# A change to a kernel

A Trainium2 kernel in Tile. Each change is traced through the code before it is run; then its result is given, and at the end why.

## The inputs

From the reference program:

~~~python
kernel_name = 'mk_conv_preact_d2_conv_nchw8_5b6c1f'
def setup_inputs(seed: int = 0):
    np.random.seed(seed)
    _w = jnp.asarray
    def _rec_inputs():
        import jax
        import jax.numpy as jnp
        _gk = jax.random.key(seed)
        x = 0.4999 + 0.2886 * jax.random.normal(jax.random.fold_in(_gk, 1), (32, 8, 256, 256), jnp.float32)
        return x
    x = _rec_inputs()
    def _L0_conv_setup():
        import jax, jax.numpy as jnp
        import numpy as np
        B, C_IN, C_OUT, HID, H, W = (32, 8, 8, 128, 256, 256)
        R, EPS, BETA, STEPS = (3.9, 0.3, 0.15, 15)
        GATE_HID = 8
        def _conv(x, w, b=None, groups=1):
            kh, kw = (w.shape[-2], w.shape[-1])
            y = jax.lax.conv_general_dilated(x, w, window_strides=(1, 1), padding=[(kh // 2, kh // 2), (kw // 2, kw // 2)], dimension_numbers=('NCHW', 'OIHW', 'NCHW'), feature_group_count=groups)
            if b is not None:
                y = y + b[None, :, None, None]
            return y
        key = jax.random.key(seed)
        ks = jax.random.split(key, 10)
        x = jax.random.uniform(ks[0], (B, C_IN, H, W), dtype=jnp.float32)
        K_raw = jnp.abs(jax.random.uniform(ks[1], (C_OUT, 1, 3, 3), dtype=jnp.float32))
        K_local = K_raw / K_raw.sum(axis=(-1, -2), keepdims=True)
        s = 0.05
        Wp = jax.random.normal(ks[2], (HID, C_IN, 3, 3), dtype=jnp.float32) * s
        bp = jax.random.normal(ks[3], (HID,), dtype=jnp.float32) * s
        Wu = jax.random.normal(ks[4], (C_OUT, HID, 1, 1), dtype=jnp.float32) * s
        bu = jax.random.normal(ks[5], (C_OUT,), dtype=jnp.float32) * s
        gate_in = C_IN + 2 * C_OUT
        Wg1 = jax.random.normal(ks[6], (GATE_HID, gate_in, 3, 3), dtype=jnp.float32) * s
        bg1 = jax.random.normal(ks[7], (GATE_HID,), dtype=jnp.float32) * s
        Wg2 = jax.random.normal(ks[8], (C_OUT, GATE_HID, 1, 1), dtype=jnp.float32) * s
        bg2 = jax.random.normal(ks[9], (C_OUT,), dtype=jnp.float32) * s
        return dict(x=x, K_local=K_local, Wp=Wp, bp=bp, Wu=Wu, bu=bu, Wg1=Wg1, bg1=bg1, Wg2=Wg2, bg2=bg2)
    _L0_conv_all = _L0_conv_setup()
    _L0_conv_in = {k: v for k, v in _L0_conv_all.items() if k in ('K_local', 'Wp', 'bp', 'Wu', 'bu', 'Wg1', 'bg1', 'Wg2', 'bg2', )}
    del _L0_conv_all
    def _L1_conv_setup():
        import jax
        import jax.numpy as jnp
        from jax import lax
        import numpy as np
        MAX_Q = 127.0
        def _quantize(v, scale):
            return jnp.clip(jnp.round(v * scale), -MAX_Q, MAX_Q)
        key = jax.random.key(seed)
        kx, kw, kb = jax.random.split(key, 3)
        x = jax.random.normal(kx, (32, 8, 384, 384), dtype=jnp.float32)
        weight = jax.random.normal(kw, (8, 8, 3, 3), dtype=jnp.float32) * 0.1
        bias = jax.random.normal(kb, (8,), dtype=jnp.float32) * 0.01
        return {'x': x, 'weight': weight, 'bias': bias}
    _L1_conv_all = _L1_conv_setup()
    _L1_conv_in = {k: v for k, v in _L1_conv_all.items() if k in ('weight', 'bias', )}
    del _L1_conv_all
    return {
        "x": x,
        "L0_conv_K_local": _L0_conv_in["K_local"],
        "L0_conv_Wp": _L0_conv_in["Wp"],
        "L0_conv_bp": _L0_conv_in["bp"],
        "L0_conv_Wu": _L0_conv_in["Wu"],
        "L0_conv_bu": _L0_conv_in["bu"],
        "L0_conv_Wg1": _L0_conv_in["Wg1"],
        "L0_conv_bg1": _L0_conv_in["bg1"],
        "L0_conv_Wg2": _L0_conv_in["Wg2"],
        "L0_conv_bg2": _L0_conv_in["bg2"],
        "L1_conv_weight": _L1_conv_in["weight"],
        "L1_conv_bias": _L1_conv_in["bias"],
    }
~~~

## The kernel

This version passes the check below. Parts that the changes do not touch are left out, as marked.

~~~python
from contextlib import ExitStack
import numpy as np
import concourse.bass as bass
import concourse.tile as tile
from concourse import mybir
from concourse._compat import with_exitstack
F32 = mybir.dt.float32
BF16 = mybir.dt.bfloat16
F32R = mybir.dt.float32r
AF = mybir.ActivationFunctionType
ALU = mybir.AluOpType
AX = mybir.AxisListType
DRAM = bass.MemoryType.DRAM
PSUM = bass.MemoryType.PSUM
P = 128
C = 8
H = W = 256
HID = 128
R_CML, EPS_CML, BETA, STEPS = 3.9, 0.3, 0.15, 15
GN_EPS = 1e-5
MAX_Q = 127.0
ROUND = 1.5 * 2.0**23
NB = 19
STEP = 14
PW = W + 2
PROWS = 268
ROW = 2 * C * PW
R4 = 32
NT = 9
TSTEP = 28
NJ = W // 4
GB = 4
NBUF = 3 * GB
FLOOR = -1.0e12
K_M, K_A, K_B, K_MASK, K_JUNK, K_GRP = 0, 384, 512, 640, 644, 646
K_COLS = 650
def _constants():
# ... lines 38 to 42 left out
    same = (c[:, None] // 2) == (c[None, :] // 2)
# ... lines 44 to 54 left out
    for g in range(4):
        k[:, K_GRP + g] = c // 2 == g
    return k
def _patches(kl):
    q, r = np.arange(P) // R4, 2 * (np.arange(P) % 16) + np.arange(P) // 16 % 2
    dq, ky = q[:, None] - q[None, :], r[:, None] - r[None, :] + 1
    upper = (q >= 2)[:, None] & np.ones((P, P), bool)
    kxs = [dq + 2, dq, np.where(upper, dq - 2, dq + 4)]
    out, centre = np.zeros((P, kl.shape[0], 3, P), np.float32), np.zeros((P, 3, P), np.float32)
    for i, kx in enumerate(kxs):
        ok = (kx >= 0) & (kx <= 2) & (ky >= 0) & (ky <= 2)
        for c in range(kl.shape[0]):
            out[:, c, i, :] = np.where(ok, kl[c][ky.clip(0, 2), kx.clip(0, 2)], 0.0)
        centre[:, i, :] = (kx == 1) & (ky == 1)
    return out, centre
@with_exitstack
def kernel_body(
# ... lines 72 to 85 left out
):
    nc = tc.nc
    B = x.shape[0]
    V, S, G, T = nc.vector, nc.scalar, nc.gpsimd, nc.tensor
    def dram_ap(t, offset, dims):
        return bass.AP(t.tensor, t.offset + offset, dims)
    cp = ctx.enter_context(tc.tile_pool(name="const", bufs=1))
    dp = ctx.enter_context(tc.tile_pool(name="scratch", bufs=1, space=DRAM))
    masks = cp.tile([P, 4], F32, name="masks")
    sel_a = cp.tile([P, P], F32, name="sel_a")
    sel_b = cp.tile([P, P], F32, name="sel_b")
    avg = cp.tile([P, P], F32, name="avg")
    mhalf = cp.tile([P, 4], F32, name="mhalf")
    lw = cp.tile([P, C, 3, P], F32, name="lw")
    junk = cp.tile([P, 2], F32, name="junk")
    grp = cp.tile([P, 4], F32, name="grp")
    mean_x = cp.tile([P, B, 4], F32, name="mean_x")
    rstd_x = cp.tile([P, B, 4], F32, name="rstd_x")
    gw = cp.tile([P, 9, P], F32, name="gw")
    gw2 = cp.tile([P, P], F32, name="gw2")
    qw = cp.tile([P, 3, P], BF16, name="qw")
    wp_hi = cp.tile([P, 3, HID], F32R, name="wp_hi")
    wp_lo = cp.tile([P, 3, HID], F32R, name="wp_lo")
    wu_z = cp.tile([HID, 56], F32, name="wu_z")
    bp_sb = cp.tile([P, 1], F32, name="bp_sb")
    bv = cp.tile([P, 4], F32, name="bv")
    sw = cp.tile([P, 1], F32, name="sw")
    mean_y = cp.tile([P, B], F32, name="mean_y")
    rstd_y = cp.tile([P, B], F32, name="rstd_y")
    dev_y = cp.tile([P, B], F32, name="dev_y")
    zt = cp.tile([P, 64], F32, name="zt")
    xp_s = [dp.tile([PROWS, 2, C, PW], F32, name=f"xp_s{i}") for i in range(NBUF)]
    xq_s = [dp.tile([C, H, 4, NJ], F32, name=f"xq_s{i}") for i in range(NBUF)]
    cm_s = [dp.tile([PROWS, C, W], F32, name=f"cm_s{i}") for i in range(NBUF)]
    nc_s = [dp.tile([PROWS, C, W], F32, name=f"nc_s{i}") for i in range(NBUF)]
    y_s = [dp.tile([PROWS, C, W], F32, name=f"y_s{b}") for b in range(B)]
    with tc.tile_pool(name="prep", bufs=1) as pp, tc.tile_pool(name="prep2", bufs=2) as pp2:
        kt = pp.tile([P, K_COLS], F32, name="kt")
        nc.sync.dma_start(kt, konst)
        nc.sync.dma_start(lw, kloc)
        kc = pp.tile([P, 3, P], F32, name="kc")
        nc.sync.dma_start(kc, kcen)
        g1 = pp.tile([P, 216], F32, name="g1")
        nc.sync.dma_start(g1, wg1)
        g2 = pp.tile([P, C], F32, name="g2")
        nc.sync.dma_start(g2, wg2)
        wl = pp.tile([P, 72], F32, name="wl")
        nc.sync.dma_start(wl, w1)
        wp32 = pp.tile([P, 3, HID], F32, name="wp32")
# ... lines 135 to 146 left out
        ):
            k = 64 if w == W else 43
            for row, m in ((0, 1), (257, 5), (262, 5), (267, 1)):
                borders.append(
                    (
                        dram_ap(t, row * n * w, [[w, m * n], [k, w // k], [1, k]]),
                        zt[: m * n, :k].unsqueeze(1).to_broadcast([m * n, w // k, k]),
                    )
                )
        for _ in range(4 * GB):
            nc.scalar.dma_start(*borders.pop(0))
        V.tensor_copy(masks, kt[:, K_MASK : K_MASK + 4])
        V.tensor_copy(junk, kt[:, K_JUNK : K_JUNK + 2])
        V.tensor_copy(grp, kt[:, K_GRP : K_GRP + 4])
        V.tensor_copy(sel_a, kt[:, K_A : K_A + P])
# ... lines 162 to 164 left out
        lin = -R_CML * (1.0 - BETA)
        V.tensor_scalar(kc, kc, lin * (1.0 - EPS_CML), None, ALU.mult)
        for c in range(C):
            V.scalar_tensor_tensor(lw[:, c], lw[:, c], lin * EPS_CML, kc, ALU.mult, ALU.add)
        def blocks(dst, src, off):
            for dy in range(3):
                t = kt[:, K_M + dy * P : K_M + (dy + 1) * P].rearrange("p (r o) -> p r o", o=C)
                w = src[:, off(dy) : off(dy) + C].unsqueeze(1).to_broadcast([P, 16, C])
                if dy == 0:
                    V.tensor_tensor(dst.rearrange("p (r o) -> p r o", o=C), t, w, ALU.mult)
                else:
                    tmp = pp2.tile([P, P], F32, name="tmp", tag="tmp")
                    V.tensor_tensor(tmp.rearrange("p (r o) -> p r o", o=C), t, w, ALU.mult)
                    V.tensor_tensor(dst, dst, tmp, ALU.add)
        for s in range(3):
            for dx in range(3):
                blocks(gw[:, s * 3 + dx, :], g1, lambda dy: ((s * 3 + dy) * 3 + dx) * C)
        V.tensor_tensor(
            gw2.rearrange("p (r o) -> p r o", o=C),
            kt[:, K_M + P : K_M + 2 * P].rearrange("p (r o) -> p r o", o=C),
            g2.unsqueeze(1).to_broadcast([P, 16, C]),
            ALU.mult,
        )
        wmax = pp.tile([P, 1], F32, name="wmax")
        V.tensor_reduce(wmax, wl, AX.X, ALU.max, apply_absolute_value=True)
        wall = pp.tile([P, 1], F32, name="wall")
        G.partition_all_reduce(wall, wmax, P, bass.bass_isa.ReduceOp.max)
        V.reciprocal(sw, wall)
        V.tensor_scalar(sw, sw, MAX_Q, None, ALU.mult)
        V.tensor_scalar(wl, wl, sw, None, ALU.mult)
        V.tensor_scalar(wl, wl, ROUND, ROUND, ALU.add, ALU.subtract)
        V.tensor_scalar(wl, wl, MAX_Q, -MAX_Q, ALU.min, ALU.max)
        for dx in range(3):
            t32 = pp2.tile([P, P], F32, name="t32", tag="t32")
            blocks(t32, wl, lambda dy: (dy * 3 + dx) * C)
            V.tensor_copy(qw[:, dx, :], t32)
    with ExitStack() as one:
        one.enter_context(tc.manual_schedule(engines={mybir.EngineType.PE}))
        pool = lambda name, bufs, **kw: one.enter_context(
            tc.tile_pool(name=name, bufs=bufs, reuse_waits="tile", **kw)
        )
        hp, xp, sp2, gp, bp2 = pool("hp", 12), pool("xp", 4), pool("sp2", 1), pool("gp", 3), pool("bp2", 2)
        st, imp, wk, wk1, np_ = pool("st", 2), pool("imp", 3), pool("wk", 2), pool("wk1", 2), pool("np", 1)
        ps_c, ps_a = pool("ps_c", 6, space=PSUM), pool("ps_a", 2, space=PSUM)
        fixed = lambda shape, name, dt=F32: np_.tile(shape, dt, name=name)
        hi, lo = fixed([P, 2, 2, PW], "hi", F32R), fixed([P, 2, 2, PW], "lo", F32R)
# ... lines 211 to 219 left out
        TU = 2 * NT
        m_a = [fixed([P, TU, NJ + 2], f"m_a{i}") for i in range(2)]
        m_b = [fixed([P, TU, NJ + 1], f"m_b{i}") for i in range(2)]
        d_a = [fixed([P, TU, NJ], f"d_a{i}") for i in range(4)]
        d_b = [fixed([P, TU, NJ + 1], f"d_b{i}") for i in range(4)]
        for t in m_a:
            G.memset(t[:, :, 0], 0.0)
            G.memset(t[:, :, NJ + 1], 0.0)
        for t in d_b:
            G.memset(t[:, :, 0], 0.0)
            G.memset(t[:, :, NJ], 0.0)
        def normalise(jobs):
            def begin(b, gs):
                xrs = []
                for g in gs:
                    xr = xp.tile([P, 2, 2, W], F32, name="xr", tag="xr")
                    nc.sync.dma_start(
                        xr.rearrange("p c h w -> p (c h) w"),
                        dram_ap(x, (b * C + 2 * g) * H * W, [[W, P], [P * W, 4], [1, W]]),
                    )
                    xrs.append(xr)
                return b, gs, xrs
            def take(b, gs, xrs):
                mv = st.tile([P, 2, 2], F32, name="mv", tag="mv")
                stats = st.tile([P, 2, 2, 6], F32, name="stats", tag="stats")
                for i, xr in enumerate(xrs):
                    for j in range(2):
                        V.bn_stats(stats[:, i, j, :], xr[:, j].rearrange("p h w -> p (h w)"))
                    V.bn_aggr(mv[:, i, :], stats[:, i].rearrange("p j s -> p (j s)"))
                return b, gs, xrs, mv
            def scale(b, gs, xrs, mv):
                n = len(gs)
                m = mean_x[:, b, gs[0] : gs[0] + n]
                pm = ps_c.tile([P, 512], F32, name="pm", tag="pt")
                T.matmul(pm[:, 0:n], avg, mv[:, :n, 0], start=True, stop=True)
                V.tensor_copy(m, pm[:, 0:n])
                e = st.tile([P, 2], F32, name="e", tag="e")[:, :n]
                V.tensor_tensor(e, mv[:, :n, 0], m, ALU.subtract)
                V.tensor_tensor(e, e, e, ALU.mult)
                V.tensor_tensor(e, e, mv[:, :n, 1], ALU.add)
                return e
            def stores(b, g, xq):
                for h in range(2):
# ... lines 263 to 266 left out
                for h in range(2):
                    for j, src in enumerate((hi, lo)):
                        nc.sync.dma_start(
                            dram_ap(
# ... lines 271 to 273 left out
                            ),
                            src.bitcast(F32)[:, :, h, :],
                        )
                ready.add((b, g))
            def end(b, gs, xrs, e):
                n = len(gs)
                pv = ps_c.tile([P, 512], F32, name="pv", tag="pt")
                T.matmul(pv[:, 0:n], avg, e, start=True, stop=True)
                rstd = rstd_x[:, b, gs[0] : gs[0] + n]
                V.tensor_scalar(rstd, pv[:, 0:n], GN_EPS, None, ALU.add)
                G.tensor_tensor(rstd, rstd, mhalf[:, 0:n], ALU.pow)
                for g, xr in zip(gs, xrs):
                    flat = xr.rearrange("p c h w -> p (c h w)")
                    V.tensor_scalar(
                        flat, flat, mean_x[:, b, g : g + 1], rstd_x[:, b, g : g + 1],
                        ALU.subtract, ALU.mult,
                    )
                    xq = sp2.tile([P, 2, 2, 4, NJ], F32, name="xq", tag="xq")
                    S.activation(
                        xq.rearrange("p c h q j -> p (c h) q j"),
                        xr.rearrange("p c h (j q) -> p (c h) q j", q=4),
                        AF.Copy,
                    )
                    inner = lambda t: t[:, :, :, 1 : 1 + W]
                    V.tensor_copy(inner(hi), xr)
                    G.tensor_tensor(inner(lo), xr, inner(hi).bitcast(F32), ALU.subtract)
                    yield 0.5
                    stores(b, g, xq)
                    yield 0.5
            ahead = None
            for job in [*jobs, None]:
                now = begin(*job) if job else None
                yield 0.5
                if ahead:
                    e = scale(*ahead)
                    yield 1.0
                    yield from end(*ahead[:3], e)
                ahead = take(*now) if job else None
                yield 0.5
        NG = B // GB
        ready = set()
        def lattice(g):
            def load(u):
                c, out, dmas = u % C, [], []
                assert all((u // C * GB + i, c // 2) in ready for i in range(GB))
                for s in range(2):
                    i = (2 * u + s) % 4
                    da, db = d_a[i], d_b[i]
                    for k in range(2):
                        src = xq_s[((u // C) * GB + 2 * s + k) % NBUF]
                        ts = slice(NT * k, NT * k + NT)
                        for i in range(8):
                            q, odd = divmod(i, 2)
                            dims = [[2 * W, 16], [TSTEP * W, NT], [1, NJ]]
                            dmas.append(
                                (
                                    da[16 * i : 16 * i + 16, ts, :],
                                    dram_ap(src, (c * H + odd) * W + q * NJ, dims),
                                )
                            )
                    dmas.append((db[R4:, :, 0:NJ], da[: P - R4, :, :]))
                    dmas.append((db[:R4, :, 1 : 1 + NJ], da[P - R4 :, :, :]))
                    out.append((da, db))
                return out, dmas
            def begin(ds, ts):
                (da, _), (_, db) = ds
                V.scalar_tensor_tensor(
                    m_a[0][:, ts, 1 : 1 + NJ], da[:, ts, :], 1.0, da[:, ts, :], ALU.subtract, ALU.mult
                )
                V.scalar_tensor_tensor(m_b[1][:, ts, :], db[:, ts, :], 1.0, db[:, ts, :], ALU.subtract, ALU.mult)
                for t in (*ds[0], *ds[1]):
                    S.activation(t[:, ts, :], t[:, ts, :], AF.Copy, scale=BETA)
            def store(b, c, fmt, t, k):
                dmas = []
                for q in range(4):
                    o = 1 if fmt == "b" and q == 0 else 0
                    phase = (q if fmt == "a" else (q + 3) % 4) * NJ
                    for odd in range(2):
                        part = R4 * q + 16 * odd
                        dst = dram_ap(
                            cm_s[b % NBUF],
                            ((3 + odd) * C + c) * W + phase,
                            [[2 * C * W, 14], [TSTEP * C * W, NT], [1, NJ]],
                        )
                        dmas.append((dst, t[part + 1 : part + 15, NT * k : NT * k + NT, o : o + NJ]))
                qs = ((0, 4, 0, 0),) if fmt == "a" else ((0, 1, 3, 1), (1, 4, 0, 0))
                for i, row, tile_ in ((0, 0, 0), (15, H - 2, NT - 1)):
                    for q0, q1, phase, o in qs:
                        dst = dram_ap(
                            cm_s[b % NBUF],
                            ((1 + row) * C + c) * W + phase * NJ,
                            [[NJ, q1 - q0], [C * W, 2], [1, NJ]],
                        )
                        dmas.append(
                            (dst, t[R4 * q0 + i : R4 * q1 : 16, NT * k + tile_, o : o + NJ])
                        )
                return dmas
            def background(n):
                for _ in range(min(n, len(later))):
                    nc.sync.dma_start(*later.pop(0))
                    n -= 1
                    issued[0] += 1
                if g == 0 and units.keys() - {0}:
                    for _ in range(min(n, len(borders))):
                        nc.sync.dma_start(*borders.pop(0))
            def exchange(t, k):
                above, below = slice(NT * k, NT * k + NT - 1), slice(NT * k + 1, NT * k + NT)
                nc.sync.dma_start(t[0::16, below, :], t[14::16, above, :])
                nc.sync.dma_start(t[15::16, above, :], t[1::16, below, :])
            tiles = [slice(6 * i, 6 * i + 6) for i in range(3)]
            if g == 0:
                units[0], dmas = load(0)
                for d in dmas:
                    nc.sync.dma_start(*d)
                for ts in tiles:
                    begin(units[0], ts)
            for c in range(C):
                u = g * C + c
                ds = units[u]
                for step in range(STEPS):
                    if step == 7 and u + 1 < NG * C:
                        units[u + 1], dmas = load(u + 1)
                        later.extend(dmas)
                    if step == STEPS - 1:
                        background(len(later))
                    for i, ts in enumerate(tiles):
                        jobs = []
                        for s in range(2):
                            a2b = (step + s) % 2 == 0
                            n = NJ + 1 if a2b else NJ
                            pt = ps_c.tile([P, 512], F32, name="pt", tag="pt")
                            jobs.append((s, a2b, n, pt[:, : 6 * n].rearrange("p (t j) -> p t j", j=n)))
                        for part in range(3):
                            for s, a2b, n, pt in jobs:
                                own = m_a[s][:, ts, 1 : 2 + NJ] if a2b else m_b[s][:, ts, 0:NJ]
                                beside = m_a[s][:, ts, 0 : 1 + NJ] if a2b else m_b[s][:, ts, 1 : 1 + NJ]
                                low = a2b == (part != 1)
                                half = slice(0, 64) if low else slice(64, P)
                                k = 2 if part == 2 else 0 if a2b else 1
                                T.matmul(
                                    pt[half], lw[:, c, k, half], beside if part == 2 else own,
                                    start=part < 2, stop=part > 0,
                                )
                        for s, a2b, n, pt in jobs:
                            gt = gp.tile([P, 6 * (NJ + 1)], F32, name="gt", tag="gt")
                            gt = gt[:, : 6 * n].rearrange("p (t j) -> p t j", j=n)
                            d = ds[s][1 if a2b else 0]
                            V.scalar_tensor_tensor(gt, pt, FLOOR, d[:, ts, :], ALU.max, ALU.add)
                            if step == STEPS - 1:
                                V.tensor_scalar(d[:, ts, :], gt, 0.0001, 1.0 - 0.0001, ALU.max, ALU.min)
                                continue
                            to = m_b[s][:, ts, :] if a2b else m_a[s][:, ts, 1 : 1 + NJ]
                            V.scalar_tensor_tensor(to, gt, 1.0, gt, ALU.subtract, ALU.mult)
                            if a2b:
                                edge = m_b[s][:, ts, 0 : NJ + 1 : NJ]
                                G.tensor_tensor(
                                    edge, edge, junk.unsqueeze(1).to_broadcast([P, 6, 2]), ALU.mult
                                )
                        for s, a2b, n, pt in jobs:
                            for k in range(2):
                                if i != k + 1:
                                    continue
                                if step == STEPS - 1:
                                    b = g * GB + 2 * s + k
                                    later.extend(store(b, c, "b" if a2b else "a", ds[s][1 if a2b else 0], k))
                                elif not a2b:
                                    exchange(m_a[s], k)
                        if step == STEPS - 1 and u + 1 in units:
                            begin(units[u + 1], ts)
                        background(3)
                    yield 5.91
            stored[g] = issued[0] + len(later)
            if g == NG - 1:
                background(len(later))
        ROWS = ((2, 4, 10, 12, 3, 5, 11, 13), (1, 6, 8, 14, 7, 9))
        FIRST, LAST = (2, 4, 10, 12), (1, 7, 9, 14)
        RUNS = (
            (((2, 4, 0),), ((10, 4, 0),)),
            (((6, 2, 0), (1, 1, 2)), ((8, 2, 0), (14, 1, 2))),
        )
        def rows(b, p, part):
            im = imp.tile([P, 2, 4, PW], F32R, name="im", tag="im")
            if p == 9:
                for q in range(2):
                    nc.sync.dma_start(
                        im.bitcast(F32)[64 * q : 64 * q + 48, 0, :2, :],
                        dram_ap(xp_s[b % NBUF], (252 + 2 * q) * ROW, [[PW, 48], [ROW, 2], [1, PW]]),
                    )
                return im
            for q, runs in enumerate(RUNS[part]):
                for first, n, at in runs:
                    for k in range(2):
                        nc.sync.dma_start(
                            im.bitcast(F32)[64 * q : 64 * q + 48, k, at : at + n, :],
                            dram_ap(
                                xp_s[b % NBUF],
                                (28 * p + STEP * k + first - 1) * ROW,
                                [[PW, 48], [ROW, n], [1, PW]],
                            ),
                        )
            return im
        loaded = {}
        def nca(b):
            def hidden(pair):
                phs = [ps_c.tile([P, 512], F32, name="ph", tag="pt") for _ in pair]
                n = pair[0].shape[1] * W
                for dx in range(3):
                    for w in (wp_hi, wp_lo):
                        for i, (ph, rhs) in enumerate(zip(phs, pair)):
                            T.matmul(
                                ph[:, :n].rearrange("p (h w) -> p h w", w=W),
                                w[64 * i : 64 * i + 48, dx, :],
                                rhs[:, :, dx : dx + W],
                                start=(dx == 0 and w is wp_hi),
                                stop=(dx == 2 and w is wp_lo),
                            )
                hs = []
                for ph in phs:
                    h = hp.tile([P, 512], F32, name="h", tag="h")
                    S.activation(h[:, :n], ph[:, :n], AF.Relu, bias=bp_sb)
                    hs.append(h)
                return hs
            def place(acc, rr, h, cols, first, last):
                g, i = rr // 4, rr % 4
                T.matmul(
                    acc[32 * g : 32 * g + 32, :cols], wu_z[:, 24 - 8 * i : 56 - 8 * i], h,
                    start=first, stop=last,
                )
            def products(acc, part, hs):
                for rr in ROWS[part]:
                    place(acc, rr, hs[rr], 512, rr in FIRST, rr in LAST)
            pend = done = None
            def drain():
                acc, p, part, hs = pend
                products(acc, part, hs)
                if part == 1:
                    o = wk.tile([P, 2, W], F32, name="nca", tag="nca", bufs=3)
                    S.activation(
                        o, acc.rearrange("p (k w) -> p k w", w=W), AF.Sigmoid, bias=bv[:, 2:3]
                    )
                    return (
                        dram_ap(
                            nc_s[b % NBUF],
# ... lines 517 to 522 left out
            for p in range(9):
                for part in range(2):
                    im = ahead
                    ahead = rows(b, p + part, 1 - part)
                    hs = {}
                    for i in range(4 - part):
                        two = hidden([im[64 * q : 64 * q + 48, :, i, :] for q in range(2)])
                        for q, runs in enumerate(RUNS[part]):
                            first, n, at = runs[0] if i < runs[0][1] else runs[1]
                            hs[first + i - at] = two[q]
                        if i == 1 and pend:
                            if done:
# ... lines 535 to 537 left out
                            yield 4.8
                        elif i == 1 or i == 3 - part:
                            yield 1.4 * (i % 2 + 1)
                    if part == 0:
                        acc = ps_a.tile([P, 512], F32, name="acc", tag="acc")
                    pend = (acc, p, part, hs)
            im = ahead
            if all((b + 1, g) in ready for g in range(4)):
# ... lines 546 to 552 left out
            acc = ps_a.tile([P, 512], F32, name="acc", tag="acc")
# ... lines 554 to 556 left out
            o = wk.tile([P, 2, W], F32, name="nca", tag="nca", bufs=3)
# ... lines 558 to 560 left out
        def scales(b):
            sc = st.tile([P, 4], F32, name="sc", tag="sc")
            pick = st.tile([P, 4], F32, name="pick", tag="pick")
            for i, t in enumerate((mean_x, rstd_x)):
                V.tensor_tensor(pick, t[:, b, :], grp, ALU.mult)
                V.tensor_reduce(sc[:, i : i + 1], pick, AX.X, ALU.add)
            for i in range(2):
                V.tensor_tensor(sc[:, 2 + i : 3 + i], sc[:, 0:1], masks[:, 2 + i : 3 + i], ALU.mult)
            return sc
        def stage(b, p, sc):
            k0, n = 2 * p, (2 if p < 9 else 1)
            xnb, cmb, nb = xnbs[p % 2], cmbs[(10 * b + p) % 3], nbs[(10 * b + p) % 3]
            nc.sync.dma_start(
# ... lines 574 to 576 left out
            cq = bp2.tile([P, 2, W], F32, name="cq", tag="cq")
# ... lines 578 to 581 left out
            xb = bp2.tile([P, 2, W], F32, name="xb", tag="xb", bufs=3)
            if p in (0, 9):
                G.memset(xb, 0.0)
            for k in range(n):
                r0, r1_ = (1 if k0 + k == 0 else 0), (16 if k0 + k < NB - 1 else 5)
                nc.sync.dma_start(
                    xb[r0 * C : r1_ * C, k, :],
# ... lines 589 to 593 left out
                )
            return xnb, xb, cmb, nb, cq, k0, n, sc
        def arrange(xnb, xb, cmb, nb, cq, k0, n, sc):
            for k in range(n):
# ... lines 598 to 601 left out
            for k in range(n):
                i = 2 if k0 + k == 0 else 3 if k0 + k == NB - 1 else 0
                V.tensor_scalar(
                    xnb[:, k, 1 : 1 + W], xb[:, k, :], sc[:, i : i + 1], sc[:, 1:2],
                    ALU.subtract, ALU.mult,
                )
            d = wk1.tile([P, 2, W], F32, name="d", tag="d")
            nin = nb[:, :n, 1 : 1 + W]
            G.tensor_tensor(d[:, :n, :], cmb[:, :n, 1 : 1 + W], nin, ALU.subtract)
            G.tensor_tensor(xb[:, :n, :], xb[:, :n, :], nin, ALU.add)
            return xnb, cmb, nb, d, xb
        staged = {}
        def begin_gate(b):
            sc = scales(b)
            return sc, stage(b, 0, sc)
        def gate(b):
            st_a = st.tile([P, 9, 6], F32, name="st_a", tag="st_a")
            st_b = st.tile([P, 6], F32, name="st_b", tag="st_b")
            mx = st.tile([P, 10], F32, name="mx", tag="mx")
            mn = st.tile([P, 10], F32, name="mn", tag="mn")
            def finish(p, r1, d, f):
                k0, n = 2 * p, (2 if p < 9 else 1)
                cols = n * W
                three = lambda t: t[:, :cols].rearrange("p (k w) -> p k w", w=W)
                pg = ps_c.tile([P, 512], F32, name="pg", tag="pt")
                for half in (slice(0, 64), slice(64, P)):
                    T.matmul(pg[half, :cols], gw2[:, half], r1[:, :cols], start=True, stop=True)
                gt = wk.tile([P, 512], F32, name="gate", tag="gate", bufs=3)
                S.activation(gt[:, :cols], pg[:, :cols], AF.Sigmoid, bias=bv[:, 1:2])
                y = gt
                V.tensor_tensor(three(y), three(gt), d[:, :n, :], ALU.mult)
                V.tensor_tensor(three(y), three(y), f[:, :n, :], ALU.add)
                rows = STEP if p < 9 else 4
                to_store = (
                    dram_ap(
# ... lines 637 to 639 left out
                )
                V.bn_stats(st_a[:, p, :] if p < 9 else st_b, y[:, :cols])
                V.tensor_reduce(mx[:, p : p + 1], y[:, :cols], AX.X, ALU.max)
                V.tensor_reduce(mn[:, p : p + 1], y[:, :cols], AX.X, ALU.min)
                return to_store
            last = done = None
            if b not in staged:
                staged[b] = begin_gate(b)
                yield 2.0
                staged[b] = staged[b][0], arrange(*staged[b][1])
            sc, ahead = staged.pop(b)
            for p in range(10):
                n = 2 if p < 9 else 1
                xnb, cmb, nb, d, f = ahead
                pa = ps_a.tile([P, 512], F32, name="pa", tag="acc")
                three = pa[:, : n * W].rearrange("p (k w) -> p k w", w=W)
                i = 0
                for s, t in ((0, xnb), (1, cmb), (2, nb)):
                    if s == 2 and p < 9:
                        ahead = arrange(*ahead)
                    elif s == 2 and b + 1 in staged:
                        staged[b + 1] = staged[b + 1][0], arrange(*staged[b + 1][1])
                    for dx in range(3):
                        for half in (slice(0, 64), slice(64, P)):
                            T.matmul(
                                three[half], gw[:, s * 3 + dx, half], t[:, :n, dx : dx + W],
                                start=(i == 0), stop=(i == 8),
                            )
# ... lines 668 to 672 left out
                    if s == 0 and p < 9:
                        ahead = stage(b, p + 1, sc)
                    elif s == 0 and (b + 1) % GB:
                        staged[b + 1] = begin_gate(b + 1)
                    if s == 1 and sums:
                        sums.pop(0)()
                    if s == 2:
                        r1 = wk.tile([P, 512], F32, name="r1", tag="r1")
                        S.activation(r1[:, : n * W], pa[:, : n * W], AF.Relu, bias=bv[:, 0:1])
                        last = (p, r1, d, f)
                    yield 3.5 if s == 0 and p else 2.6
            if done:
                nc.sync.dma_start(*done)
# ... lines 686 to 688 left out
            ma = st.tile([P, 2], F32, name="ma", tag="ma")
            mb = st.tile([P, 2], F32, name="mb", tag="mb")
            e = st.tile([P, 2], F32, name="e2", tag="e2")
            m, rstd = mean_y[:, b : b + 1], rstd_y[:, b : b + 1]
            def total(a, c):
                pm = ps_c.tile([P, 512], F32, name="pm", tag="pt")
                T.matmul(pm[:, 0:1], sel_a, a, start=True, stop=False)
                T.matmul(pm[:, 0:1], sel_b, c, start=False, stop=True)
                return pm[:, 0:1]
            def gather():
                V.bn_aggr(ma, st_a.rearrange("p k s -> p (k s)"))
                V.bn_aggr(mb, st_b)
            def means():
                V.tensor_copy(m, total(ma[:, 0:1], mb[:, 0:1]))
                for i, t in enumerate((ma, mb)):
                    V.tensor_tensor(e[:, i : i + 1], t[:, 0:1], m, ALU.subtract)
                    V.tensor_tensor(e[:, i : i + 1], e[:, i : i + 1], e[:, i : i + 1], ALU.mult)
                    V.tensor_tensor(e[:, i : i + 1], e[:, i : i + 1], t[:, 1:2], ALU.add)
            def deviations():
                V.tensor_scalar(rstd, total(e[:, 0:1], e[:, 1:2]), GN_EPS, None, ALU.add)
                G.tensor_tensor(rstd, rstd, mhalf[:, 0:1], ALU.pow)
                d = st.tile([P, 6], F32, name="dv", tag="dv")
# ... lines 711 to 715 left out
                for i in range(2):
                    lo_, hi_ = d[:, 2 * i + 1 : 2 * i + 2], d[:, 2 * i : 2 * i + 1]
                    V.tensor_scalar(lo_, lo_, -1.0, None, ALU.mult)
                    V.tensor_tensor(d[:, 4 + i : 5 + i], hi_, lo_, ALU.max)
                    V.tensor_tensor(
                        d[:, 4 + i : 5 + i], d[:, 4 + i : 5 + i], masks[:, i : i + 1], ALU.mult
                    )
                V.tensor_tensor(d[:, 4:5], d[:, 4:5], d[:, 5:6], ALU.max)
                V.tensor_tensor(dev_y[:, b : b + 1], d[:, 4:5], rstd, ALU.mult)
            sums.extend((gather, means, deviations))
        def chain(*gens):
            for gen in gens:
                yield from gen
        def together(main, t_main, filler, t_filler):
            done_m = done_f = 0.0
            for w in main:
                done_m += w
                while filler and done_f * t_main < done_m * t_filler:
                    try:
                        done_f += next(filler)
                    except StopIteration:
                        filler = None
            if filler:
                for _ in filler:
                    pass
        def both(a, t_a, b, t_b):
            done_a = done_b = 0.0
            while a or b:
                if b is None or a and done_a * t_b <= done_b * t_a:
                    w = next(a, None)
                    if w is None:
                        a = None
                        continue
                    done_a += w
                else:
                    w = next(b, None)
                    if w is None:
                        b = None
                        continue
                    done_b += w
                yield w
        def prep(g, groups=((0, 1), (2, 3))):
            return normalise([(b, gs) for gs in groups for b in range(g * GB, g * GB + GB)])
        def images(f, g):
            for b in range(g * GB, g * GB + GB):
                yield from f(b)
        units, later, issued, stored, sums = {}, [], [0], {}, []
        def after(g, gen):
            while issued[0] < stored[g]:
                yield 4.0
            yield from gen
        T_NCA, T_GATE, T_PREP, T_LATTICE = 520.0, 340.0, 34.0, 8 * 45 * 1.97
# ... lines 768 to 784 left out
    with ExitStack() as two:
        two.enter_context(tc.manual_schedule())
        pool = lambda name, bufs, **kw: two.enter_context(
            tc.tile_pool(name=name, bufs=bufs, reuse_waits="tile", **kw)
# ... lines 789 to 791 left out
        def load(b):
            y = yp.tile([P, NB, W], F32, name="yb", tag="yb")
            (nc.sync if b < 4 else nc.scalar).dma_start(
                y, dram_ap(y_s[b], 0, [[W, P], [STEP * C * W, NB], [1, W]])
            )
            return y
        ys = {b: load(b) for b in range(4)}
        gmax = sp.tile([P, 1], F32, name="gmax")
        V.tensor_reduce(gmax, dev_y, AX.X, ALU.max)
        gall = sp.tile([P, 1], F32, name="gall")
        G.partition_all_reduce(gall, gmax, P, bass.bass_isa.ReduceOp.max)
        sx = sp.tile([P, 1], F32, name="sx")
        V.reciprocal(sx, gall)
        V.tensor_scalar(sx, sx, MAX_Q, None, ALU.mult)
        inv = sp.tile([P, 1], F32, name="inv")
        V.tensor_tensor(inv, sx, sw, ALU.mult)
        V.reciprocal(inv, inv)
        qs = sp.tile([P, B], F32, name="qs")
        V.tensor_scalar(qs, rstd_y, sx, None, ALU.mult)
        qwm = sp.tile([P, 2, 3, P], BF16, name="qwm")
        for i in range(2):
            V.tensor_scalar(qwm[:, i], qw, masks[:, 2 + i : 3 + i], None, ALU.mult)
        qt = [[qp.tile([P, n, PW], BF16, name=f"qt{i}{j}") for j, n in enumerate((10, 9))] for i in range(2)]
        for t in (*qt[0], *qt[1]):
            G.memset(t[:, :, 0], 0.0)
            G.memset(t[:, :, PW - 1], 0.0)
        HALVES = ((0, 10), (10, NB))
        def scaled(b, y, h):
            h0, h1 = HALVES[h]
            t = tp.tile([P, 10, W], F32, name="tq", tag="tq")[:, : h1 - h0, :]
            V.tensor_scalar(
                t, y[:, h0:h1, :], mean_y[:, b : b + 1], qs[:, b : b + 1], ALU.subtract, ALU.mult
            )
            V.tensor_scalar(t, t, ROUND, ROUND - MAX_Q, ALU.add, ALU.max)
            return t
        def quantised(b, t, h):
            for k0, k1 in ((0, 10),) if h == 0 else ((0, 8), (8, 9)):
                V.tensor_scalar(
                    qt[b % 2][h][:, k0:k1, 1 : 1 + W], t[:, k0:k1, :], ROUND + MAX_Q, ROUND,
                    ALU.min, ALU.subtract,
                )
        def convolved(b, h):
            h0, h1 = HALVES[h]
            o = op.tile([P, 10, W], F32, name="ob", tag="ob")
            for k0 in range(0, h1 - h0, 2):
                n = min(2, h1 - h0 - k0)
                pt = ps.tile([P, 512], F32, name="pt2", tag="pt2")
# ... lines 839 to 853 left out
        def store(queue, b, o, h, ks):
            for k in ks:
                rows = STEP if k < NB - 1 else 4
                queue.dma_start(
                    dram_ap(out, b * C * H * W + STEP * k * W, [[W, rows], [H * W, C], [1, W]]),
                    o[C : C + rows * C, k - HALVES[h][0], :],
                )
# ... lines 861 to 886 left out
):
# ... lines 888 to 890 left out
    rep = lambda v: np.tile(v, (16, 1))
# ... lines 892 to 914 left out
    aps = [
        nc.dram_tensor(f"in_{k}_dram", v.shape, mybir.dt.from_np(v.dtype), kind="ExternalInput").ap()
        for k, v in ins.items()
    ]
    aps.append(nc.dram_tensor("out_0_dram", a(x).shape, F32, kind="ExternalOutput").ap())
# ... lines 920 to 924 left out
~~~

## The check

Each version is built for the chip and then run in the instruction-level simulator with its race detector on. The run must end, and the outputs must be finite and agree with the reference within bounds. A version can fail by a data race, a semaphore race, a deadlock, NaN or inf, wrong values, a read of memory that it has not written, or a refusal by the build. The simulator fills memory that was never written with NaN and refuses most reads of bytes that still belong to an earlier tile. Tile gives a tile its slot at its first write; tiles of one tag take their slots in the order in which the code first writes them, while other ready work may be reordered; a deadlock over slots is found when the kernel is built. The race detector takes semaphore waits and drains, with what follows from them, as order. Queue order serves between TensorE's matmuls and transposes, except in the row-tile case below; on another engine it does not order a compute instruction's write after an earlier compute instruction's read, whatever the distance. It also counts as data races, when nothing orders them, two engines on one PSUM bank and 32-partition quadrant, reads included; two matmuls from different row tiles of one tiling mode into one bank and quadrant; and two Pool instructions in which different Q7 cores both read or both write the same 16 partitions, the cores being counted from each operand's start partition. A wait on an engine's compute instruction covers its earlier compute instructions. Most reads of SBUF or PSUM bytes last written under another tensor's name are refused, padding included.

## Change 1, to the kernel above

~~~diff
--- before.py
+++ after.py
@@ -396,24 +396,40 @@
                         later.extend(dmas)
                     if step == STEPS - 1:
                         background(len(later))
+                    def job(i, s):
+                        a2b = (step + s) % 2 == 0
+                        n = NJ + 1 if a2b else NJ
+                        pt = ps_c.tile([P, 512], F32, name="pt", tag="pt")
+                        return s, a2b, n, pt[:, : 6 * n].rearrange("p (t j) -> p t j", j=n)
+                    def blocks_of(i, one, diagonal, first):
+                        s, a2b, n, pt = one
+                        ts = tiles[i]
+                        own = m_a[s][:, ts, 1 : 2 + NJ] if a2b else m_b[s][:, ts, 0:NJ]
+                        beside = m_a[s][:, ts, 0 : 1 + NJ] if a2b else m_b[s][:, ts, 1 : 1 + NJ]
+                        k = 0 if a2b else 1
+                        low, high = slice(0, 64), slice(64, P)
+                        if diagonal:
+                            parts = ((low, low, k, own), (high, high, k, own))
+                        elif a2b:
+                            parts = ((low, high, k, own), (high, low, 2, beside))
+                        else:
+                            parts = ((high, low, k, own), (low, high, 2, beside))
+                        for src, dst, w, rhs in parts:
+                            T.matmul(
+                                pt[dst], lw[src, c, w, dst], rhs[src], start=first, stop=not first
+                            )
+                    work = []
+                    def turn(i, first):
+                        if first:
+                            work.append([job(i, s) for s in range(2)])
+                        x0, x1 = work[i]
+                        for s, one in ((0, x0), (1, x1)):
+                            blocks_of(i, one, (s == 0) == first, first)
+                    TURNS = (((0, True), (1, True), (0, False)), ((2, True), (1, False)), ((2, False),))
                     for i, ts in enumerate(tiles):
-                        jobs = []
-                        for s in range(2):
-                            a2b = (step + s) % 2 == 0
-                            n = NJ + 1 if a2b else NJ
-                            pt = ps_c.tile([P, 512], F32, name="pt", tag="pt")
-                            jobs.append((s, a2b, n, pt[:, : 6 * n].rearrange("p (t j) -> p t j", j=n)))
-                        for part in range(3):
-                            for s, a2b, n, pt in jobs:
-                                own = m_a[s][:, ts, 1 : 2 + NJ] if a2b else m_b[s][:, ts, 0:NJ]
-                                beside = m_a[s][:, ts, 0 : 1 + NJ] if a2b else m_b[s][:, ts, 1 : 1 + NJ]
-                                low = a2b == (part != 1)
-                                half = slice(0, 64) if low else slice(64, P)
-                                k = 2 if part == 2 else 0 if a2b else 1
-                                T.matmul(
-                                    pt[half], lw[:, c, k, half], beside if part == 2 else own,
-                                    start=part < 2, stop=part > 0,
-                                )
+                        for t in TURNS[i]:
+                            turn(*t)
+                        jobs = work[i]
                         for s, a2b, n, pt in jobs:
                             gt = gp.tile([P, 6 * (NJ + 1)], F32, name="gt", tag="gt")
                             gt = gt[:, : 6 * n].rearrange("p (t j) -> p t j", j=n)
~~~

### Trace

1. The diff has one hunk, inside `lattice`, per step.
- `job(i, s)` allocates one `ps_c` tile (tag `pt`, 6 slots, one bank each), viewed as `[P, 6, n]`, n = 65 if `a2b`, else 64.
- `blocks_of` replaces three matmuls with K = 128 by four with K = 64: `T.matmul(pt[dst], lw[src, c, w, dst], rhs[src], start=first, stop=not first)`.
- `turn` and `TURNS` interleave the first and second halves of the three tiles' accumulation groups.
- `jobs = work[i]` feeds the unchanged VectorE code. No wait is removed by hand; `m_a`, `m_b`, `lw` are the buffers read.

2. Do the four blocks give the same sum as the three old matmuls? With q = partition // 32, low is q in {0,1} and high is q in {2,3}. `dq` is source q minus output q.
- For `a2b` the old code wrote low from `lw[:, c, 0, low]` on `own`, and high from `lw[:, c, 0, high]` on `own` plus `lw[:, c, 2, high]` on `beside`.
- The new code has, for output low, (low, k=0, own) and (high, k=2, beside). The block (high to low, k=0) has kx = dq+2 with dq in 1..3, so kx is 3..5 and the block is zero.
- The block (high to low, k=2) has kx = dq-2, nonzero for dq = 2, 3. The old code never applied it to output low.

3. Step 2 read the old `half` wrongly; it is recomputed here. `low = a2b == (part != 1)`: for `a2b`, part 0 is low, part 1 is high, part 2 is low.
- So the old output low is k=0 on `own` plus k=2 on `beside`, and the old output high is k=0 on `own` only.
- Dropped for output low: (high, k=0), zero by step 2, and (low, k=2), with kx = dq+4, dq in -1..1, so 3..5, zero.
- Output high keeps both (high, k=0) and (low, k=0).
- For not `a2b`: part 0 high and part 1 low with k=1, part 2 high with k=2. Output low keeps both sources. Output high drops (low, k=1), with kx = dq in -3..-1, zero. It also drops (high, k=2), with kx = dq-2 in -3..-1, zero. It keeps (low, k=2, beside).
- `centre` uses the same `kx`, so it vanishes on those blocks too. The arithmetic matches.

4. Are the accumulation flags right? Each job gets one `first` call and one second call, and each call writes low once and high once.
- `start=True` clears the bits of the bank on the two quadrants written. Low and high are different quadrants, so neither clears the other.
- The second call adds with `start=False`. Each job has its own bank, and the groups close correctly.

5. Are the operands legal? `lw[src, ...]` and `rhs[src]` both start at partition 0 or both at 64. The output starts at 0 or 64. All are allowed tile positions, in a 64×64 tiling. The free size is 6×65 = 390 fp32, under 512. `lw` is written in the prep block under its own name, before any read. Nothing here for the build to refuse.

6. Do the slots suffice? In loop i=0, `turn(0,True)` and `turn(1,True)` take 4 `pt` slots. Tile 0's VectorE reads are then traced and free 2. In i=1, `turn(2,True)` takes 2 more. At most 6 tiles are live, and the `yield 5.91` comes after all three tiles are consumed, so other generators find earlier tiles releasable. A `pt` tile held across a yield by `drain` or `nca` cannot be checked, since those lines are partly left out. The printed lines show no slot cycle.

7. Does the earlier issue of tile 1's matmuls read stale `m_a`/`m_b`? At step 0, s=0 reads `m_a[0]` and writes `m_b[0]`; s=1 reads `m_b[1]` and writes `m_a[1]`. Reads and writes within a step go to opposite buffers.
- `exchange(m_a[s], k)` acts on the buffer written in this step.
- At step 14, `begin(units[u+1], ts)` writes `m_a[0][:, ts]` and `m_b[1][:, ts]`, which step 14 reads (s=0 `a2b`). It runs after tile i's second turn, on the same `ts` only. Tile 1's second turn in i=1 reads `tiles[1]`, not yet overwritten.
The values read are the intended ones.

8. What lands in each bank, and from which row tile? Group 0, c=0, step 0, loop i=0. Banks: A0, A1 for tile 0 (s=0, s=1), B0, B1 for tile 1. Row tile is `src`.
- `turn(0,True)`: s=0 diagonal: mm1 row low to A0 low, mm2 row high to A0 high. s=1 (not `a2b`) off-diagonal: mm3 row high to A1 low, mm4 row low to A1 high.
- `turn(1,True)`: mm5 to mm8, the same on B0, B1.
- `turn(0,False)`: s=0 off-diagonal, `a2b`: mm9 row low to A0 high, mm10 row high to A0 low. s=1 diagonal: mm11 row low to A1 low, mm12 row high to A1 high.
- mm1 and mm10 write A0 quadrants 0-1 from row tiles 0 and 64. mm2 and mm9 write A0 quadrants 2-3 from row tiles 64 and 0. The pairs mm3/mm11 and mm4/mm12 do the same on A1.
- The old matmuls used all 128 rows, one row tile, so queue order served.

9. Does anything order mm1 before mm10? The Trainium skill, in "PSUM — Partial Sum Buffer", states that different row tiles cannot access one bank at the same time and that software must synchronise them. It adds that two such writes of one tiling mode into one bank and quadrant raise the collision error, at 4 or more fp32 columns per matmul.
- The check accepts TensorE queue order except across row tiles. The 7 or 8 matmuls in between are distance only.
- Order needs a wait on mm1's completion before mm10. `blocks_of` has no wait, drain or manual dependency, and Tile gives two TensorE instructions queue order only.
- An indirect route would need PE to wait on another engine that itself waited on mm1 or later. Between mm1 and mm10 PE waits on the producers of `m_a[0]`, `m_b[1]` and on slot release for A1, B0, B1.
- On the first trip the producers are the `begin` calls and, for the edge columns of `m_a[0]`, the `G.memset` calls, all traced before any lattice matmul. A slot's earlier reader is traced before mm1 as well. None of these waited on mm1.
- The first VectorE read of A0, `V.scalar_tensor_tensor(gt, pt, FLOOR, ...)`, comes after mm10.
The pair is unordered on the first trip.

10. Middle and last trips: at odd steps `a2b` swaps between s=0 and s=1, but each half still gets one low-row and one high-row write. In loop i=1 and i=2 the pairs for B and for tile 2 repeat the pattern. The contrast is `hidden`, where `w[64*i : 64*i+48]` writes `phs[i]`, one bank per row tile.

11. Weighing: arithmetic, flags, operands, slots and data order close in steps 3 to 7. The one fault found is in steps 8 and 9, two 64-row matmuls from different row tiles into one bank and quadrant with only queue order between them. It stands on every schedule, since PE is manually scheduled in this order, and is met at the first lattice step. The simulator's values would be right, so the forecast is that the race detector reports a PSUM bank conflict first.

Verdict before the run: it fails with a data race (chance of passing: 10 in 100).

### Result

The version failed with a data race.

~~~text
PsumBankConflict: PSUM bank conflict (core 0): PE WRITE(pt_585) and the earlier PE WRITE(pt_585) both use PSUM bank 1, partitions 64-95, and nothing orders them: the earlier instruction is PE instruction #10 and engine PE is only synchronized with PE instructions through #8. PSUM collision: two Tensor Engine matmuls from different row tiles (stationary operands at SBUF partitions 64 and 0, tiling mode 64x64) write the same PSUM bank quadrant (partitions 64-127 and 64-127) without ordering. The PE array runs different row tiles of one tiling mode concurrently; on trn2 this is NRT error 1004 (PSUM_COLLISION) at 4 or more fp32 columns per matmul and silently wrong sums at 1-2 columns.
Prior Instruction I-588 :  PE Matmult out=[dt.float32@pt_585_set+32768:[[512, 64], [1, 390]]] in=[dt.float32@m_a0_391_set+76033:[[1188, 64], [66, 6], [1, 65]], dt.float32@lw_65_set+196672:[[3072, 64], [1, 64]]] start_tensor_calc=True stop_tensor_calc=False tile_size=(64, 64) tile_position=(64, 64) 
Current Instruction I-597 :  PE Matmult out=[dt.float32@pt_585_set+32768:[[512, 64], [1, 390]]] in=[dt.float32@m_a0_391_set+1:[[1188, 64], [66, 6], [1, 65]], dt.float32@lw_65_set+64:[[3072, 64], [1, 64]]] start_tensor_calc=False stop_tensor_calc=True tile_size=(64, 64) tile_position=(0, 64) 
~~~

## Trying a fix

Steps 8 and 9 found it: pt_585 in bank 1 is A0. PE #10 writes its upper half from row tile 64, the later matmul from row tile 0, and PE is synchronised only through #8. Each row tile needs its own bank, with VectorE adding the two.

~~~diff
--- before.py
+++ after.py
@@ -400,6 +400,8 @@
                         a2b = (step + s) % 2 == 0
                         n = NJ + 1 if a2b else NJ
-                        pt = ps_c.tile([P, 512], F32, name="pt", tag="pt")
-                        return s, a2b, n, pt[:, : 6 * n].rearrange("p (t j) -> p t j", j=n)
+                        pts = [ps_c.tile([P, 512], F32, name="pt", tag="pt") for _ in range(2)]
+                        return s, a2b, n, [
+                            pt[:, : 6 * n].rearrange("p (t j) -> p t j", j=n) for pt in pts
+                        ]
                     def blocks_of(i, one, diagonal, first):
                         s, a2b, n, pt = one
@@ -417,5 +419,6 @@
                         for src, dst, w, rhs in parts:
                             T.matmul(
-                                pt[dst], lw[src, c, w, dst], rhs[src], start=first, stop=not first
+                                pt[int(src == high)][dst], lw[src, c, w, dst], rhs[src],
+                                start=True, stop=True,
                             )
                     work = []
@@ -426,5 +429,5 @@
                         for s, one in ((0, x0), (1, x1)):
                             blocks_of(i, one, (s == 0) == first, first)
-                    TURNS = (((0, True), (1, True), (0, False)), ((2, True), (1, False)), ((2, False),))
+                    TURNS = tuple(((i, True), (i, False)) for i in range(3))
                     for i, ts in enumerate(tiles):
                         for t in TURNS[i]:
@@ -435,5 +438,6 @@
                             gt = gt[:, : 6 * n].rearrange("p (t j) -> p t j", j=n)
                             d = ds[s][1 if a2b else 0]
-                            V.scalar_tensor_tensor(gt, pt, FLOOR, d[:, ts, :], ALU.max, ALU.add)
+                            V.scalar_tensor_tensor(gt, pt[0], FLOOR, d[:, ts, :], ALU.max, ALU.add)
+                            V.scalar_tensor_tensor(gt, pt[1], FLOOR, gt, ALU.max, ALU.add)
                             if step == STEPS - 1:
                                 V.tensor_scalar(d[:, ts, :], gt, 0.0001, 1.0 - 0.0001, ALU.max, ALU.min)
~~~

Each bank now receives two matmuls of one row tile, in separate quadrants, and its reuse waits for the VectorE read. A tile takes four of six slots; the next tile's last two wait for earlier reads, so the old interleave, which would need eight, is gone. Both partial sums are clamped, so junk rows stay near -2e12 and their squares finite. The remaining risk is rounding: the sum order changes over 15 chaotic steps. Chance of passing: 83 in 100.

The patched version passed the check.

The pass confirms the cure: each `pt` tile is written from one row tile, and its bank is reused only after the VectorE read, so the concurrent pair no longer exists, and the four 64-row blocks stay. The try's "Each row tile needs its own bank" is stricter than the rule: a wait that covers the earlier matmul's completion would also order the pair. It also shows that the slots suffice and that the changed rounding stays within the bounds. Given up are the interleave of the tiles and the sum in PSUM: a job takes two banks and a second VectorE add. No other printed place needs mending; the patched version was not run on a chip.

## Why change 1 failed

The deciding rule is the Trainium skill's, in "PSUM — Partial Sum Buffer", and the check applies it: different row tiles of one tiling mode writing one bank and quadrant need software synchronisation; in the check, matmuls placed in between supply none. Before the change `lw[:, c, k, half]` read all 128 partitions from one row tile, where queue order serves.

On a chip an overlap at 390 columns gives error 1004; whether six matmuls of distance prevent it was not run.

The trace in hindsight. The forecast was right. Steps 8 and 9 decided it; the reported pair is step 8's mm2 and mm9. Step 9 followed mm1/mm10, but mm9 against mm2 is met first, and "The 7 or 8 matmuls in between" misses it: that pair has 6 (mm3 to mm8). Step 2's "The old code never applied it to output low" is false: for `a2b`, part 2 is low with k=2 on `beside`. Its sentence that the old code wrote high with `lw[:, c, 2, high]` on `beside` is false for the same reason; step 3 corrected both. The message bears out step 9's finding that no indirect wait covers the earlier matmul. The run built, which settles step 6's slot doubt for the failing version. Step 11's "values would be right" was not tested: the run stopped at the race, and the patched version forms its sums in another order.

To carry over. When a change splits a matmul's contraction into blocks that start at different SBUF partitions, list the row tile of every write into each PSUM bank and quadrant. Where two row tiles of one tiling mode share one, look for a wait or an explicit drain that covers the earlier matmul's completion, directly or through another engine, or give each row tile its own bank; in the check, other matmuls placed in between do not order them.
